# A change to a kernel

A Trainium2 kernel in Tile for eight cores. Each change is traced through the code before it is run; then its result is given, and at the end why.

## The inputs

From the reference program:

~~~python
kernel_name = 'mk_seq_preln_d1_jaxref_r8_cb554c'
~~~

The reference program's inputs, by name, type and shape, before any split over the cores:

~~~text
L0_attn_x: bfloat16 [4, 1024, 256]
L0_attn_W_attn: bfloat16 [256, 576]
L0_attn_W_out: bfloat16 [1024, 256]
L0_attn_b_out: bfloat16 [256]
L0_ffn_W_base: bfloat16 [256, 256]
L0_ffn_b_base: bfloat16 [256]
L0_ffn_A_s: bfloat16 [256, 16]
L0_ffn_B_s: bfloat16 [16, 256]
L0_ffn_A_r: bfloat16 [6, 256, 16]
L0_ffn_B_r: bfloat16 [6, 16, 256]
L0_ffn_W_router: bfloat16 [256, 6]
L0_ffn_b_router: bfloat16 [6]
~~~

## The kernel

This version passes the check below.

~~~python
from contextlib import ExitStack
import numpy as np
import ml_dtypes
import concourse.bass as bass
import concourse.tile as tile
from concourse import mybir
BF = mybir.dt.bfloat16
FH = mybir.dt.float16
F32 = mybir.dt.float32
U32 = mybir.dt.uint32
AF = mybir.ActivationFunctionType
OP = mybir.AluOpType
ET = mybir.EngineType
GROUPS = [list(range(8))]
LO, HI = 1e-28, 1e28
EPS = 1e-5
def input_shard_spec():
    return {"L0_attn_x": (("core_a", "core_b"), None, None)}
def _tables():
    pos = np.arange(1024, dtype=np.float64)
    inv = 1.0 / 10000.0 ** (np.arange(0, 16, 2, dtype=np.float64) / 16)
    ang = np.concatenate([pos[:, None] * inv, pos[:, None] * inv], axis=1).T
    sgn = np.where(np.arange(16) < 8, -1.0, 1.0)[:, None]
    c, s = np.cos(ang), np.sin(ang) * sgn
    tk = np.tile(np.concatenate([c, s, c, s], axis=0), (2, 1))
    tq = 0.25 * np.tile(np.concatenate([c, c, s, s], axis=0), (2, 1))
    tk = tk.reshape(128, 2, 512).transpose(1, 0, 2)
    tq = tq.reshape(128, 2, 512).transpose(1, 0, 2)
    return tk.astype(np.float16), tq.astype(np.float16)
def kernel(tc: tile.TileContext, ins: dict, outs: list) -> None:
    nc = tc.nc
    out = outs[0]
    x = ins["L0_attn_x"]
    tk_np, tq_np = _tables()
    tk_d = nc.inline_tensor(np.ascontiguousarray(tk_np), name="tk_tab")
    tq_d = nc.inline_tensor(np.ascontiguousarray(tq_np), name="tq_tab")
    idh_d = nc.inline_tensor(np.eye(128, dtype=np.float16), name="idh_tab")
    idb_d = nc.inline_tensor(np.eye(128, dtype=ml_dtypes.bfloat16), name="idb_tab")
    pid = nc.sync.partition_id()
    half = nc.sync.snap(pid % 2)
    other = nc.sync.snap(1 - half)
    with ExitStack() as es:
        cpool = es.enter_context(tc.sbuf_pool(name="const", bufs=1))
        wk = es.enter_context(tc.sbuf_pool(name="work", bufs=2))
        ppool = es.enter_context(tc.sbuf_pool(name="pp", bufs=14))
        ps_s = es.enter_context(tc.psum_pool(name="ps_s", bufs=2))
        ps_a = es.enter_context(tc.psum_pool(name="ps_a", bufs=1))
        ps_m = es.enter_context(tc.psum_pool(name="ps_m", bufs=2))
        nc.scalar.preload_act_table_set("natural_log_exp_and_others")
        x_sb = cpool.tile([128, 8, 256], BF, name="x_sb")
        tk = cpool.tile([128, 2, 512], FH, name="tk")
        tq = cpool.tile([128, 512], FH, name="tq")
        def load_x(a, b, h_, off):
            nc.sync.dma_start(out=x_sb[:, a:b, :], in_=x[0, bass.ds(h_ * 512 + off * 128, (b - a) * 128), :].rearrange("(t p) d -> p t d", p=128))
        wat = cpool.tile([128, 2, 576], BF, name="wat")
        wat_src = ins["L0_attn_W_attn"].rearrange("(c p) n -> p c n", p=128)
        nc.scalar.dma_start(out=wat[:, :, 0:320], in_=wat_src[:, :, 0:320])
        identh = cpool.tile([128, 128], FH, name="identh")
        nc.scalar.dma_start(out=identh[:], in_=idh_d[:, :])
        load_x(0, 2, half, 0)
        load_x(2, 4, half, 2)
        nc.sync.dma_start(out=tk[:, 0:1, :], in_=tk_d[bass.ds(half, 1), :, :].rearrange("o p n -> p o n"))
        nc.sync.dma_start(out=tq[:].unsqueeze(1), in_=tq_d[bass.ds(half, 1), :, :].rearrange("o p n -> p o n"))
        load_x(4, 8, other, 0)
        nc.sync.dma_start(out=tk[:, 1:2, :], in_=tk_d[bass.ds(other, 1), :, :].rearrange("o p n -> p o n"))
        nc.sync.dma_start(out=wat[:, :, 320:576], in_=wat_src[:, :, 320:576])
        ident = cpool.tile([128, 128], BF, name="ident")
        nc.sync.dma_start(out=ident[:], in_=idb_d[:, :])
        wout = cpool.tile([128, 2, 4, 256], BF, name="wout")
        wo_src = ins["L0_attn_W_out"].rearrange("(a j i e) n -> a j e i n", a=2, j=2, i=4)
        for gp in range(2):
            for j in range(2):
                nc.sync.dma_start(out=wout[64 * j:64 * j + 64, gp, :, :], in_=wo_src[gp, j])
        bo_bc = cpool.tile([128, 256], BF, name="bo_bc")
        nc.sync.dma_start(out=bo_bc[:], in_=ins["L0_attn_b_out"][:].unsqueeze(0).to_broadcast([128, 256]))
        bb_bc = cpool.tile([128, 256], BF, name="bb_bc")
        nc.sync.dma_start(out=bb_bc[:], in_=ins["L0_ffn_b_base"][:].unsqueeze(0).to_broadcast([128, 256]))
        br_bc = cpool.tile([128, 6], BF, name="br_bc")
        nc.sync.dma_start(out=br_bc[:], in_=ins["L0_ffn_b_router"][:].unsqueeze(0).to_broadcast([128, 6]))
        wbase = cpool.tile([128, 2, 256], BF, name="wbase")
        nc.sync.dma_start(out=wbase[:], in_=ins["L0_ffn_W_base"].rearrange("(c p) n -> p c n", p=128))
        acat = cpool.tile([128, 2, 120], BF, name="acat")
        bcat = cpool.tile([112, 256], BF, name="bcat")
        for c in range(2):
            nc.sync.dma_start(out=acat[:, c, 0:16], in_=ins["L0_ffn_A_s"][c * 128:(c + 1) * 128, :])
            nc.sync.dma_start(
                out=acat[:, c, 16:112].rearrange("p (e r) -> p e r", e=6),
                in_=ins["L0_ffn_A_r"][:, c * 128:(c + 1) * 128, :].rearrange("e p r -> p e r"))
            nc.sync.dma_start(out=acat[:, c, 112:118], in_=ins["L0_ffn_W_router"][c * 128:(c + 1) * 128, :])
        nc.sync.dma_start(out=bcat[0:16, :], in_=ins["L0_ffn_B_s"][:, :])
        nc.sync.dma_start(out=bcat[16:112, :], in_=ins["L0_ffn_B_r"].rearrange("e r d -> (e r) d"))
        zw = cpool.tile([128, 512], BF, name="zw")
        epst = cpool.tile([128, 2], F32, name="epst")
        negh = cpool.tile([128, 1], F32, name="negh")
        iota6 = cpool.tile([128, 6], F32, name="iota6")
        ones32 = cpool.tile([128, 128], F32, name="ones32")
        V_sb = cpool.tile([128, 8, 4, 65], BF, name="V_sb")
        lgs = [cpool.tile([128, 8], F32, name=f"lg{i}") for i in range(2)]
        w7s = [cpool.tile([128, 7], F32, name=f"w7{i}") for i in range(2)]
        wq = cpool.tile([128, 2, 4, 4, 2, 16], BF, name="wq")
        wkk = cpool.tile([128, 2, 4, 2, 16], BF, name="wkk")
        wqx = cpool.tile([128, 2, 4, 4, 4, 16], BF, name="wqx")
        wkx = cpool.tile([128, 2, 4, 4, 16], BF, name="wkx")
        KT = [cpool.tile([128, 1024], FH, name=f"KT{g}") for g in range(2)]
        QT = [cpool.tile([128, 4, 512], FH, name=f"QT{g}") for g in range(2)]
        xT = cpool.tile([128, 2, 1024], FH, name="xT")
        xn = cpool.tile([128, 8, 256], FH, name="xn")
        st = cpool.tile([128, 8, 6], F32, name="st")
        mv = cpool.tile([128, 8, 2], F32, name="mv")
        rstd = cpool.tile([128, 8], F32, name="rstd")
        nb = cpool.tile([128, 8], F32, name="nb")
        xb = cpool.tile([128, 4, 256], F32, name="xb")
        rall = cpool.tile([128, 4, 2, 2, 4], F32, name="rall")
        every = cpool.tile([128, 4, 8, 256], BF, name="every")
        ov = out.rearrange("b (h q p) d -> q p (b h) d", h=2, q=4)
        tkf = tk[:].rearrange("p a b -> p (a b)")
        def w_q(gp, c, i):
            return wqx[:, c, i, 2 * gp:2 * gp + 2, :, :].rearrange("p g b d -> p (g b d)")
        def w_k(gp, c):
            return wkx[:, c, 2 * gp:2 * gp + 2, :, :].rearrange("p g b d -> p (g b d)")
        def prep_k(c):
            ks = wat[:, c, 256:320].rearrange("p (g d) -> p g d", g=4)
            for b in range(2):
                nc.vector.tensor_copy(wkx[:, c, :, 2 * b, :], ks)
                nc.vector.tensor_copy(wkx[:, c, :, 2 * b + 1, 0:8], ks[:, :, 8:16])
                nc.vector.tensor_copy(wkx[:, c, :, 2 * b + 1, 8:16], ks[:, :, 0:8])
        def prep_q(eng, gp, c):
            qs = wat[:, c, 0:256].rearrange("p (g i d) -> p i g d", g=4, i=4)[:, :, 2 * gp:2 * gp + 2, :]
            gs = slice(2 * gp, 2 * gp + 2)
            for b in range(2):
                eng(wqx[:, c, :, gs, b, :], qs)
                eng(wqx[:, c, :, gs, 2 + b, 0:8], qs[:, :, :, 8:16])
                eng(wqx[:, c, :, gs, 2 + b, 8:16], qs[:, :, :, 0:8])
        def q_mm(gp, qc, pool, tag):
            pq = pool.tile([128, 4, 128], F32, name="pq", tag=tag)
            for i in range(4):
                for c in range(2):
                    nc.tensor.matmul(pq[:, i, :], lhsT=w_q(gp, c, i), rhs=xT[:, c, qc * 128:(qc + 1) * 128], start=(c == 0), stop=(c == 1))
            return pq
        def q_mul(pq, dst, qc):
            nc.vector.tensor_tensor(out=dst[:, :, qc * 128:(qc + 1) * 128], in0=pq[:],
                                    in1=tq[:, qc * 128:(qc + 1) * 128].unsqueeze(1).to_broadcast([128, 4, 128]), op=OP.mult)
        def q_chunk(gp, qc, dst=None):
            q_mul(q_mm(gp, qc, ps_m, "m"), dst or QT[gp], qc)
        def k_mm(gp, t0, n):
            w = n * 128
            pk = ps_m.tile([128, 512], F32, name="pk", tag="m")
            for c in range(2):
                nc.tensor.matmul(pk[:, 0:w], lhsT=w_k(gp, c), rhs=xT[:, c, t0 * 128:t0 * 128 + w], start=(c == 0), stop=(c == 1))
            return pk
        def k_mul(pk, dst, t0, n):
            w = n * 128
            nc.vector.tensor_tensor(out=dst[:, t0 * 128:t0 * 128 + w], in0=pk[:, 0:w], in1=tkf[:, t0 * 128:t0 * 128 + w], op=OP.mult)
        def k_chunk(gp, t0, n, dst=None):
            k_mul(k_mm(gp, t0, n), dst or KT[gp], t0, n)
        def v_chunk(t):
            pv = ps_m.tile([128, 2, 256], F32, name="pv", tag="m")
            for j in range(2):
                for c in range(2):
                    nc.tensor.matmul(pv[:, j, :], lhsT=xT[:, c, (t + j) * 128:(t + j + 1) * 128], rhs=wat[:, c, 320:576],
                                     start=(c == 0), stop=(c == 1))
            nc.vector.tensor_copy(V_sb[:, t:t + 2, :, 0:64], pv[:].rearrange("p j (g e) -> p j g e", g=4))
        def bn(t):
            nc.vector.bn_stats(st[:, t, :], x_sb[:, t, :])
            nc.vector.bn_aggr(mv[:, t, :], st[:, t, :])
        def rst(a, b):
            nc.scalar.activation(rstd[:, a:b], mv[:, a:b, 1], AF.Ln, bias=epst[:, 0:1])
            nc.scalar.activation(rstd[:, a:b], rstd[:, a:b], AF.Exp, scale=-0.5)
        def xn_dve(t):
            nc.vector.tensor_scalar(out=xn[:, t, :], in0=x_sb[:, t, :], scalar1=mv[:, t, 0:1], scalar2=rstd[:, t:t + 1],
                                    op0=OP.subtract, op1=OP.mult)
        def xn_pool(a, b):
            for t in range(a, b):
                nc.gpsimd.tensor_scalar(out=nb[:, t:t + 1], in0=mv[:, t, 0:1], scalar1=rstd[:, t:t + 1], scalar2=-1.0,
                                        op0=OP.mult, op1=OP.mult)
                nc.gpsimd.tensor_scalar(out=xn[:, t, :], in0=x_sb[:, t, :], scalar1=rstd[:, t:t + 1], scalar2=nb[:, t:t + 1],
                                        op0=OP.mult, op1=OP.add)
        def tr_x(t, n):
            pt = ps_m.tile([128, 2, 2, 128], FH, name="pt", tag="m")
            for k in range(n):
                for c in range(2):
                    nc.tensor.transpose(pt[:, c, k, :], xn[:, t + k, c * 128:(c + 1) * 128], identh[:])
            return pt
        def cp_x(eng, pt, t, n):
            eng(xT[:, :, t * 128:(t + n) * 128], pt[:, :, 0:n, :].rearrange("p c k q -> p c k q"))
        def scores(u):
            qc, gp, kt = u
            s = ps_s.tile([128, 2, 512], F32, name="s", tag="s")
            for j in range(2):
                nc.tensor.matmul(s[:, j, :], lhsT=KT[gp][64 * j:64 * j + 64, kt * 128:(kt + 1) * 128],
                                 rhs=QT[gp][64 * j:64 * j + 64, :, qc * 128:(qc + 1) * 128], start=True, stop=True)
            return s
        def expo(s):
            p = ppool.tile([128, 2, 4, 128], BF, name="p")
            nc.scalar.activation(p[:].rearrange("p j i q -> p j (i q)"), s[:], AF.Exp)
            return p
        def pv_mm(acc, p, u):
            qc, gp, kt = u
            for j in range(2):
                for i in range(4):
                    nc.tensor.matmul(acc[:, j, i * 65:(i + 1) * 65], lhsT=p[:, j, i, :], rhs=V_sb[:, kt, 2 * gp + j, :],
                                     start=(kt == 0 and i == 0), stop=(kt == 7 and i == 3), skip_group_check=True)
        def evac(acc, qc, gp):
            av = acc[:, :, 0:260].rearrange("p j (i e) -> p j i e", i=4)
            r = rall[:, qc, gp, :, :]
            nc.vector.reciprocal(r, av[:, :, :, 64])
            ctx = wk.tile([128, 4, 2, 64], BF, name="ctx", tag="ctx")
            nc.vector.tensor_tensor(out=ctx[:].rearrange("p i j e -> p j i e"), in0=av[:, :, :, 0:64],
                                    in1=r.unsqueeze(3).to_broadcast([128, 2, 4, 64]), op=OP.mult)
            return ctx
        def ctx_t(ctx):
            pc = ps_m.tile([128, 4, 128], BF, name="pc", tag="m")
            for i in range(4):
                nc.tensor.transpose(pc[:, i, :], ctx[:, i, :, :].rearrange("p j e -> p (j e)"), ident[:])
            ctxT = wk.tile([128, 4, 128], BF, name="ctxT", tag="ctxT", bufs=4)
            nc.vector.tensor_copy(ctxT[:], pc[:])
            return ctxT
        def tail(qc, cts, last, post):
            po = ps_m.tile([128, 256], F32, name="po", tag="m")
            for b in range(8):
                nc.tensor.matmul(po[:], lhsT=cts[b // 4][:, b % 4, :], rhs=wout[:, b // 4, b % 4, :], start=(b == 0), stop=(b == 7))
            h = wk.tile([128, 256], F32, name="h")
            hc = wk.tile([128, 256], BF, name="hc")
            rs = wk.tile([128, 1], F32, name="rs")
            s2 = wk.tile([128, 6], F32, name="s2")
            m2 = wk.tile([128, 2], F32, name="m2")
            nc.vector.tensor_tensor(out=h[:], in0=po[:], in1=xb[:, qc, :], op=OP.add)
            nc.vector.bn_stats(s2[:], h[:])
            nc.vector.bn_aggr(m2[:], s2[:])
            yield
            nc.vector.tensor_scalar(out=hc[:], in0=h[:], scalar1=m2[:, 0:1], scalar2=None, op0=OP.subtract)
            if last:
                nc.scalar.activation(rs[:], m2[:, 1:2], AF.Ln, bias=epst[:, 0:1])
                nc.scalar.activation(rs[:], rs[:], AF.Exp, scale=-0.5)
            else:
                ve = wk.tile([128, 1], F32, name="ve")
                nc.gpsimd.tensor_scalar(out=ve[:], in0=m2[:, 1:2], scalar1=1.0, scalar2=EPS, op0=OP.mult, op1=OP.add)
                nc.gpsimd.tensor_tensor(out=rs[:], in0=ve[:], in1=negh[:], op=OP.pow)
            h2 = wk.tile([128, 256], F32, name="h2")
            nc.gpsimd.tensor_tensor(out=h2[:], in0=h[:], in1=bb_bc[:], op=OP.add)
            yield
            px = ps_m.tile([128, 2, 128], BF, name="px", tag="m")
            for c in range(2):
                nc.tensor.transpose(px[:, c, :], hc[:, c * 128:(c + 1) * 128], ident[:])
            xt2 = wk.tile([128, 2, 128], BF, name="xt2")
            nc.vector.tensor_copy(xt2[:], px[:])
            yield
            ph = ps_m.tile([128, 120], F32, name="ph", tag="m")
            for c in range(2):
                nc.tensor.matmul(ph[:, 0:118], lhsT=xt2[:, c, :], rhs=acat[:, c, 0:118], start=(c == 0), stop=(c == 1))
            pf = ps_m.tile([128, 256], F32, name="pf", tag="m")
            for c in range(2):
                nc.tensor.matmul(pf[:], lhsT=xt2[:, c, :], rhs=wbase[:, c, :], start=(c == 0), stop=False)
            lg, w7 = lgs[qc % 2], w7s[qc % 2]
            nc.vector.scalar_tensor_tensor(out=lg[:, 0:6], in0=ph[:, 112:118], scalar=rs[:], in1=br_bc[:], op0=OP.mult, op1=OP.add)
            m8 = wk.tile([128, 8], F32, name="m8")
            nc.vector.max(m8[:], lg[:])
            d6 = wk.tile([128, 6], F32, name="d6")
            nc.vector.tensor_scalar(out=d6[:], in0=lg[:, 0:6], scalar1=m8[:, 0:1], scalar2=None, op0=OP.subtract)
            i8 = wk.tile([128, 8], U32, name="i8")
            nc.vector.max_index(i8[:], m8[:], lg[:])
            f2 = wk.tile([128, 2], F32, name="f2")
            nc.vector.tensor_copy(f2[:], i8[:, 0:2])
            oh = wk.tile([128, 6], F32, name="oh")
            nc.vector.tensor_scalar(out=oh[:], in0=iota6[:], scalar1=f2[:, 0:1], scalar2=None, op0=OP.is_equal)
            oh2 = wk.tile([128, 6], F32, name="oh2")
            nc.vector.scalar_tensor_tensor(out=oh2[:], in0=iota6[:], scalar=f2[:, 1:2], in1=oh[:], op0=OP.is_equal, op1=OP.add)
            yield
            e6 = wk.tile([128, 6], F32, name="e6")
            se = wk.tile([128, 1], F32, name="se")
            nc.scalar.activation(e6[:], d6[:], AF.Exp, accum_out=se[:])
            yield
            rse = wk.tile([128, 1], F32, name="rse")
            nc.vector.reciprocal(rse[:], se[:])
            nc.vector.scalar_tensor_tensor(out=w7[:, 1:7], in0=e6[:], scalar=rse[:], in1=oh2[:], op0=OP.mult, op1=OP.mult)
            hw = wk.tile([128, 112], BF, name="hw")
            nc.vector.tensor_tensor(out=hw[:].rearrange("p (e r) -> p e r", e=7), in0=ph[:, 0:112].rearrange("p (e r) -> p e r", e=7),
                                    in1=w7[:].unsqueeze(2).to_broadcast([128, 7, 16]), op=OP.mult)
            yield
            pw = ps_m.tile([128, 128], BF, name="pw", tag="m")
            nc.tensor.transpose(pw[0:112, :], hw[:], ident[:])
            hwT = wk.tile([112, 128], BF, name="hwT")
            nc.vector.tensor_copy(hwT[:], pw[0:112, :])
            yield
            nc.tensor.matmul(pf[:], lhsT=hwT[:], rhs=bcat[:], start=False, stop=True)
            mine = wk.tile([128, 256], BF, name="mine")
            nc.vector.scalar_tensor_tensor(out=mine[:], in0=pf[:], scalar=rs[:], in1=h2[:], op0=OP.mult, op1=OP.add)
            yield
            post(mine)
        def gather(qc, mine):
            ev = every[:, qc, :, :]
            with tc.collective(replica_groups=GROUPS, shared_outs=[ev], sems=1) as cc:
                (recv,) = cc.sems
                cc.remote_dma_broadcast_einops(ev, mine[:], remote_sem=recv, repeat="R p f -> S p R f")
                cc.wait_inc(recv, 16, acquire=[ev])
        def store(qc):
            nc.sync.dma_start(out=ov[qc], in_=every[:, qc, :, :])
        with tc.manual_schedule(engines={ET.PE, ET.Activation, ET.DVE, ET.Pool}):
            nc.vector.memset(zw[:], 0.0)
            nc.vector.memset(epst[:, 0:1], EPS)
            nc.vector.memset(negh[:], -0.5)
            for j in range(6):
                nc.vector.memset(iota6[:, j:j + 1], float(j))
            nc.gpsimd.memset(V_sb[:, :, :, 64:65], 1.0)
            for i in range(2):
                nc.vector.memset(lgs[i][:, 6:8], -3.0e38)
                nc.vector.memset(w7s[i][:, 0:1], 1.0)
            nc.vector.memset(ones32[:], 1.0)
            wps = ps_m.tile([128, 512], F32, name="wps", tag="m")
            for _ in range(11):
                nc.tensor.matmul(wps[:], lhsT=zw[:, 0:128], rhs=zw[:], start=True, stop=True)
            prep_k(0)
            prep_k(1)
            prep_q(nc.gpsimd.tensor_copy, 0, 0)
            prep_q(nc.gpsimd.tensor_copy, 0, 1)
            bn(0)
            bn(1)
            rst(0, 1)
            rst(1, 2)
            xn_dve(0)
            pt0 = tr_x(0, 1)
            cp_x(nc.scalar.copy, pt0, 0, 1)
            xn_dve(1)
            pt1 = tr_x(1, 1)
            cp_x(nc.scalar.copy, pt1, 1, 1)
            bn(2)
            bn(3)
            rst(2, 4)
            prep_q(nc.gpsimd.tensor_copy, 1, 0)
            xn_pool(2, 4)
            prep_q(nc.gpsimd.tensor_copy, 1, 1)
            pk = k_mm(0, 0, 1)
            pq = q_mm(0, 0, ps_s, "s")
            k_mul(pk, KT[0], 0, 1)
            pk = k_mm(0, 1, 1)
            q_mul(pq, QT[0], 0)
            k_mul(pk, KT[0], 1, 1)
            units = [(0, gp, 2 * a + b) for a in range(4) for gp in range(2) for b in range(2)]
            pvorder = [0, 1, 4, 5, 8, 9, 12, 13, 2, 3, 6, 7, 10, 11, 14, 15] + list(range(16, 64))
            units += [(qc, gp, kt) for qc in range(1, 4) for gp in range(2) for kt in range(8)]
            S, P = {}, {}
            ps_s.tile([128, 2, 512], F32, name="spad", tag="s") if False else None
            S[0] = scores(units[0])
            S[1] = scores(units[1])
            k_chunk(1, 0, 2)
            pt2 = tr_x(2, 2)
            cp_x(nc.vector.tensor_copy, pt2, 2, 2)
            q_chunk(1, 0)
            k_chunk(0, 2, 2)
            pts = {}
            before = {
                1: [lambda: bn(4), lambda: bn(5)],
                2: [lambda: v_chunk(0), lambda: bn(6), lambda: bn(7)],
                3: [lambda: rst(4, 8), lambda: xn_pool(4, 8), lambda: v_chunk(2)],
                4: [lambda: k_chunk(1, 2, 2)],
                5: [lambda: pts.update(a=tr_x(4, 2)), lambda: cp_x(nc.vector.tensor_copy, pts["a"], 4, 2)],
                6: [lambda: k_chunk(0, 4, 2)],
                7: [lambda: pts.update(b=tr_x(6, 2)), lambda: cp_x(nc.vector.tensor_copy, pts["b"], 6, 2)],
                8: [lambda: k_chunk(1, 4, 4)],
                9: [lambda: k_chunk(0, 6, 2)],
                10: [lambda: v_chunk(4)],
                11: [lambda: v_chunk(6)],
                12: [lambda: q_chunk(0, 1)],
                14: [lambda: q_chunk(1, 1)],
                16: [lambda: q_chunk(0, 2)],
                17: [lambda: q_chunk(1, 2)],
                18: [lambda: q_chunk(0, 3)],
                19: [lambda: q_chunk(1, 3)],
            }
            vready = {0: 3, 1: 3, 2: 4, 3: 4, 4: 11, 5: 11, 6: 12, 7: 12}
            for qc in range(4):
                nc.gpsimd.tensor_tensor(out=xb[:, qc, :], in0=x_sb[:, qc, :], in1=bo_bc[:], op=OP.add)
            tasks = []
            ctxs, cts = {}, {}
            state = {"hold": 0, "acc": None}
            def post(qc):
                def f(mine):
                    gather(qc, mine)
                    store(qc)
                return f
            def close(qc, gp):
                ctxs[gp] = evac(state["acc"], qc, gp)
                state["acc"] = None
                def run():
                    yield
                    cts[qc, gp] = ctx_t(ctxs[gp])
                    yield
                    if gp == 1:
                        yield from tail(qc, [cts[qc, 0], cts[qc, 1]], qc == 3, post(qc))
                tasks.append(run())
            def try_pv(u):
                if state["hold"] > 0 or not pvorder:
                    return False
                k = pvorder[0]
                if k not in P or (k < 16 and u < vready[units[k][2]]):
                    return False
                pvorder.pop(0)
                qc, gp, kt = units[k]
                if kt == 0:
                    state["acc"] = ps_a.tile([128, 2, 512], F32, name="acc", tag="acc")
                pv_mm(state["acc"], P.pop(k), units[k])
                if kt == 7:
                    close(qc, gp)
                    state["hold"] = 2
                return True
            def step_tasks():
                for t in list(tasks):
                    try:
                        next(t)
                    except StopIteration:
                        tasks.remove(t)
            for u in range(64):
                P[u] = expo(S.pop(u))
                for f in before.get(u, []):
                    f()
                if u + 2 < 64:
                    S[u + 2] = scores(units[u + 2])
                if state["hold"] > 0:
                    state["hold"] -= 1
                if try_pv(u) and len(P) > 1:
                    try_pv(u)
                step_tasks()
            while pvorder or tasks:
                state["hold"] = 0
                while try_pv(99):
                    pass
                step_tasks()
~~~

## The check

Each version is built for the chip and then run in the instruction-level simulator with its race detector on. The run must end, and the outputs must be finite and agree with the reference within bounds. A version can fail by a data race, a semaphore race, a deadlock, NaN or inf, wrong values, a read of memory that it has not written, or a refusal by the build. The simulator fills memory that was never written with NaN and refuses most reads of bytes that still belong to an earlier tile. Tile gives a tile its slot at its first write; tiles of one tag take their slots in the order in which the code first writes them, while other ready work may be reordered; a deadlock over slots is found when the kernel is built.

## Change 1, to the kernel above

~~~diff
--- before.py
+++ after.py
@@ -22,10 +22,10 @@
     ang = np.concatenate([pos[:, None] * inv, pos[:, None] * inv], axis=1).T
     sgn = np.where(np.arange(16) < 8, -1.0, 1.0)[:, None]
     c, s = np.cos(ang), np.sin(ang) * sgn
-    tk = np.tile(np.concatenate([c, s, c, s], axis=0), (2, 1))
-    tq = 0.25 * np.tile(np.concatenate([c, c, s, s], axis=0), (2, 1))
-    tk = tk.reshape(128, 2, 512).transpose(1, 0, 2)
+    tq = 0.25 * np.tile(np.concatenate([c, s], axis=0), (4, 1))
     tq = tq.reshape(128, 2, 512).transpose(1, 0, 2)
+    tk = np.stack([np.tile(c, (8, 1)).reshape(128, 8, 128), np.tile(s, (8, 1)).reshape(128, 8, 128)], axis=2)
+    tk = tk.reshape(128, 2, 1024).transpose(1, 0, 2)
     return tk.astype(np.float16), tq.astype(np.float16)
 def kernel(tc: tile.TileContext, ins: dict, outs: list) -> None:
     nc = tc.nc
@@ -48,7 +48,7 @@
         ps_m = es.enter_context(tc.psum_pool(name="ps_m", bufs=2))
         nc.scalar.preload_act_table_set("natural_log_exp_and_others")
         x_sb = cpool.tile([128, 8, 256], BF, name="x_sb")
-        tk = cpool.tile([128, 2, 512], FH, name="tk")
+        tk = cpool.tile([128, 2, 4, 2, 128], FH, name="tk")
         tq = cpool.tile([128, 512], FH, name="tq")
         def load_x(a, b, h_, off):
             nc.sync.dma_start(out=x_sb[:, a:b, :], in_=x[0, bass.ds(h_ * 512 + off * 128, (b - a) * 128), :].rearrange("(t p) d -> p t d", p=128))
@@ -59,10 +59,10 @@
         nc.scalar.dma_start(out=identh[:], in_=idh_d[:, :])
         load_x(0, 2, half, 0)
         load_x(2, 4, half, 2)
-        nc.sync.dma_start(out=tk[:, 0:1, :], in_=tk_d[bass.ds(half, 1), :, :].rearrange("o p n -> p o n"))
+        nc.sync.dma_start(out=tk[:, 0, :, :, :].rearrange("p a b n -> p (a b n)").unsqueeze(1), in_=tk_d[bass.ds(half, 1), :, :].rearrange("o p n -> p o n"))
         nc.sync.dma_start(out=tq[:].unsqueeze(1), in_=tq_d[bass.ds(half, 1), :, :].rearrange("o p n -> p o n"))
         load_x(4, 8, other, 0)
-        nc.sync.dma_start(out=tk[:, 1:2, :], in_=tk_d[bass.ds(other, 1), :, :].rearrange("o p n -> p o n"))
+        nc.sync.dma_start(out=tk[:, 1, :, :, :].rearrange("p a b n -> p (a b n)").unsqueeze(1), in_=tk_d[bass.ds(other, 1), :, :].rearrange("o p n -> p o n"))
         nc.sync.dma_start(out=wat[:, :, 320:576], in_=wat_src[:, :, 320:576])
         ident = cpool.tile([128, 128], BF, name="ident")
         nc.sync.dma_start(out=ident[:], in_=idb_d[:, :])
@@ -97,12 +97,10 @@
         V_sb = cpool.tile([128, 8, 4, 65], BF, name="V_sb")
         lgs = [cpool.tile([128, 8], F32, name=f"lg{i}") for i in range(2)]
         w7s = [cpool.tile([128, 7], F32, name=f"w7{i}") for i in range(2)]
-        wq = cpool.tile([128, 2, 4, 4, 2, 16], BF, name="wq")
-        wkk = cpool.tile([128, 2, 4, 2, 16], BF, name="wkk")
-        wqx = cpool.tile([128, 2, 4, 4, 4, 16], BF, name="wqx")
-        wkx = cpool.tile([128, 2, 4, 4, 16], BF, name="wkx")
-        KT = [cpool.tile([128, 1024], FH, name=f"KT{g}") for g in range(2)]
-        QT = [cpool.tile([128, 4, 512], FH, name=f"QT{g}") for g in range(2)]
+        wqx = cpool.tile([128, 2, 4, 4, 2, 16], BF, name="wqx")
+        wkx = cpool.tile([128, 2, 2, 4, 2, 16], BF, name="wkx")
+        KT = cpool.tile([128, 1024], FH, name="KT")
+        QT = cpool.tile([128, 4, 512], FH, name="QT")
         xT = cpool.tile([128, 2, 1024], FH, name="xT")
         xn = cpool.tile([128, 8, 256], FH, name="xn")
         st = cpool.tile([128, 8, 6], F32, name="st")
@@ -113,46 +111,44 @@
         rall = cpool.tile([128, 4, 2, 2, 4], F32, name="rall")
         every = cpool.tile([128, 4, 8, 256], BF, name="every")
         ov = out.rearrange("b (h q p) d -> q p (b h) d", h=2, q=4)
-        tkf = tk[:].rearrange("p a b -> p (a b)")
-        def w_q(gp, c, i):
-            return wqx[:, c, i, 2 * gp:2 * gp + 2, :, :].rearrange("p g b d -> p (g b d)")
-        def w_k(gp, c):
-            return wkx[:, c, 2 * gp:2 * gp + 2, :, :].rearrange("p g b d -> p (g b d)")
+        tkf = tk[:].rearrange("p h t b n -> p (h t) b n")
         def prep_k(c):
             ks = wat[:, c, 256:320].rearrange("p (g d) -> p g d", g=4)
             for b in range(2):
-                nc.vector.tensor_copy(wkx[:, c, :, 2 * b, :], ks)
-                nc.vector.tensor_copy(wkx[:, c, :, 2 * b + 1, 0:8], ks[:, :, 8:16])
-                nc.vector.tensor_copy(wkx[:, c, :, 2 * b + 1, 8:16], ks[:, :, 0:8])
-        def prep_q(eng, gp, c):
-            qs = wat[:, c, 0:256].rearrange("p (g i d) -> p i g d", g=4, i=4)[:, :, 2 * gp:2 * gp + 2, :]
-            gs = slice(2 * gp, 2 * gp + 2)
-            for b in range(2):
-                eng(wqx[:, c, :, gs, b, :], qs)
-                eng(wqx[:, c, :, gs, 2 + b, 0:8], qs[:, :, :, 8:16])
-                eng(wqx[:, c, :, gs, 2 + b, 8:16], qs[:, :, :, 0:8])
-        def q_mm(gp, qc, pool, tag):
+                nc.vector.tensor_copy(wkx[:, c, 0, :, b, :], ks)
+                nc.vector.tensor_copy(wkx[:, c, 1, :, b, 0:8], ks[:, :, 8:16])
+                nc.vector.tensor_copy(wkx[:, c, 1, :, b, 8:16], ks[:, :, 0:8])
+        def prep_q(eng, c):
+            qs = wat[:, c, 0:256].rearrange("p (g i d) -> p i g d", g=4, i=4)
+            eng(wqx[:, c, :, :, 0, :], qs)
+            eng(wqx[:, c, :, :, 1, 0:8], qs[:, :, :, 8:16])
+            eng(wqx[:, c, :, :, 1, 8:16], qs[:, :, :, 0:8])
+        def q_mm(qc, pool, tag):
             pq = pool.tile([128, 4, 128], F32, name="pq", tag=tag)
             for i in range(4):
                 for c in range(2):
-                    nc.tensor.matmul(pq[:, i, :], lhsT=w_q(gp, c, i), rhs=xT[:, c, qc * 128:(qc + 1) * 128], start=(c == 0), stop=(c == 1))
+                    nc.tensor.matmul(pq[:, i, :], lhsT=wqx[:, c, i, :, :, :].rearrange("p g b d -> p (g b d)"),
+                                     rhs=xT[:, c, qc * 128:(qc + 1) * 128], start=(c == 0), stop=(c == 1))
             return pq
         def q_mul(pq, dst, qc):
             nc.vector.tensor_tensor(out=dst[:, :, qc * 128:(qc + 1) * 128], in0=pq[:],
                                     in1=tq[:, qc * 128:(qc + 1) * 128].unsqueeze(1).to_broadcast([128, 4, 128]), op=OP.mult)
-        def q_chunk(gp, qc, dst=None):
-            q_mul(q_mm(gp, qc, ps_m, "m"), dst or QT[gp], qc)
-        def k_mm(gp, t0, n):
-            w = n * 128
-            pk = ps_m.tile([128, 512], F32, name="pk", tag="m")
-            for c in range(2):
-                nc.tensor.matmul(pk[:, 0:w], lhsT=w_k(gp, c), rhs=xT[:, c, t0 * 128:t0 * 128 + w], start=(c == 0), stop=(c == 1))
+        def q_chunk(qc):
+            q_mul(q_mm(qc, ps_m, "m"), QT, qc)
+        def k_mm(t0, n):
+            pk = ps_m.tile([128, 2, 2, 128], F32, name="pk", tag="m")
+            for b in range(2):
+                for c in range(2):
+                    nc.tensor.matmul(pk[:, 0:n, b, :], lhsT=wkx[:, c, b, :, :, :].rearrange("p g r d -> p (g r d)"),
+                                     rhs=xT[:, c, t0 * 128:(t0 + n) * 128], start=(c == 0), stop=(c == 1))
             return pk
         def k_mul(pk, dst, t0, n):
-            w = n * 128
-            nc.vector.tensor_tensor(out=dst[:, t0 * 128:t0 * 128 + w], in0=pk[:, 0:w], in1=tkf[:, t0 * 128:t0 * 128 + w], op=OP.mult)
-        def k_chunk(gp, t0, n, dst=None):
-            k_mul(k_mm(gp, t0, n), dst or KT[gp], t0, n)
+            kr = wk.tile([128, 2, 2, 128], FH, name="kr", tag="kr")
+            nc.vector.tensor_tensor(out=kr[:, 0:n, :, :], in0=pk[:, 0:n, :, :], in1=tkf[:, t0:t0 + n, :, :], op=OP.mult)
+            nc.vector.tensor_tensor(out=dst[:, t0 * 128:(t0 + n) * 128].rearrange("p (t q) -> p t q", t=n), in0=kr[:, 0:n, 0, :],
+                                    in1=kr[:, 0:n, 1, :], op=OP.add)
+        def k_chunk(t0, n):
+            k_mul(k_mm(t0, n), KT, t0, n)
         def v_chunk(t):
             pv = ps_m.tile([128, 2, 256], F32, name="pv", tag="m")
             for j in range(2):
@@ -187,8 +183,9 @@
             qc, gp, kt = u
             s = ps_s.tile([128, 2, 512], F32, name="s", tag="s")
             for j in range(2):
-                nc.tensor.matmul(s[:, j, :], lhsT=KT[gp][64 * j:64 * j + 64, kt * 128:(kt + 1) * 128],
-                                 rhs=QT[gp][64 * j:64 * j + 64, :, qc * 128:(qc + 1) * 128], start=True, stop=True)
+                r = 32 * (2 * gp + j)
+                nc.tensor.matmul(s[:, j, :], lhsT=KT[r:r + 32, kt * 128:(kt + 1) * 128],
+                                 rhs=QT[r:r + 32, :, qc * 128:(qc + 1) * 128], start=True, stop=True, tile_position=(r, 0))
             return s
         def expo(s):
             p = ppool.tile([128, 2, 4, 128], BF, name="p")
@@ -248,9 +245,6 @@
             ph = ps_m.tile([128, 120], F32, name="ph", tag="m")
             for c in range(2):
                 nc.tensor.matmul(ph[:, 0:118], lhsT=xt2[:, c, :], rhs=acat[:, c, 0:118], start=(c == 0), stop=(c == 1))
-            pf = ps_m.tile([128, 256], F32, name="pf", tag="m")
-            for c in range(2):
-                nc.tensor.matmul(pf[:], lhsT=xt2[:, c, :], rhs=wbase[:, c, :], start=(c == 0), stop=False)
             lg, w7 = lgs[qc % 2], w7s[qc % 2]
             nc.vector.scalar_tensor_tensor(out=lg[:, 0:6], in0=ph[:, 112:118], scalar=rs[:], in1=br_bc[:], op0=OP.mult, op1=OP.add)
             m8 = wk.tile([128, 8], F32, name="m8")
@@ -282,6 +276,9 @@
             hwT = wk.tile([112, 128], BF, name="hwT")
             nc.vector.tensor_copy(hwT[:], pw[0:112, :])
             yield
+            pf = ps_m.tile([128, 256], F32, name="pf", tag="m")
+            for c in range(2):
+                nc.tensor.matmul(pf[:], lhsT=xt2[:, c, :], rhs=wbase[:, c, :], start=(c == 0), stop=False)
             nc.tensor.matmul(pf[:], lhsT=hwT[:], rhs=bcat[:], start=False, stop=True)
             mine = wk.tile([128, 256], BF, name="mine")
             nc.vector.scalar_tensor_tensor(out=mine[:], in0=pf[:], scalar=rs[:], in1=h2[:], op0=OP.mult, op1=OP.add)
@@ -311,8 +308,8 @@
                 nc.tensor.matmul(wps[:], lhsT=zw[:, 0:128], rhs=zw[:], start=True, stop=True)
             prep_k(0)
             prep_k(1)
-            prep_q(nc.gpsimd.tensor_copy, 0, 0)
-            prep_q(nc.gpsimd.tensor_copy, 0, 1)
+            prep_q(nc.gpsimd.tensor_copy, 0)
+            prep_q(nc.gpsimd.tensor_copy, 1)
             bn(0)
             bn(1)
             rst(0, 1)
@@ -326,48 +323,39 @@
             bn(2)
             bn(3)
             rst(2, 4)
-            prep_q(nc.gpsimd.tensor_copy, 1, 0)
             xn_pool(2, 4)
-            prep_q(nc.gpsimd.tensor_copy, 1, 1)
-            pk = k_mm(0, 0, 1)
-            pq = q_mm(0, 0, ps_s, "s")
-            k_mul(pk, KT[0], 0, 1)
-            pk = k_mm(0, 1, 1)
-            q_mul(pq, QT[0], 0)
-            k_mul(pk, KT[0], 1, 1)
-            units = [(0, gp, 2 * a + b) for a in range(4) for gp in range(2) for b in range(2)]
-            pvorder = [0, 1, 4, 5, 8, 9, 12, 13, 2, 3, 6, 7, 10, 11, 14, 15] + list(range(16, 64))
+            pk = k_mm(0, 1)
+            pq = q_mm(0, ps_a, "acc")
+            k_mul(pk, KT, 0, 1)
+            pk = k_mm(1, 1)
+            q_mul(pq, QT, 0)
+            k_mul(pk, KT, 1, 1)
+            units = [(0, gp, kt) for kt in range(8) for gp in range(2)]
+            pvorder = list(range(0, 16, 2)) + list(range(1, 16, 2)) + list(range(16, 64))
             units += [(qc, gp, kt) for qc in range(1, 4) for gp in range(2) for kt in range(8)]
             S, P = {}, {}
-            ps_s.tile([128, 2, 512], F32, name="spad", tag="s") if False else None
             S[0] = scores(units[0])
             S[1] = scores(units[1])
-            k_chunk(1, 0, 2)
             pt2 = tr_x(2, 2)
             cp_x(nc.vector.tensor_copy, pt2, 2, 2)
-            q_chunk(1, 0)
-            k_chunk(0, 2, 2)
+            k_chunk(2, 2)
             pts = {}
             before = {
-                1: [lambda: bn(4), lambda: bn(5)],
+                1: [lambda: bn(4), lambda: bn(5), lambda: rst(4, 6), lambda: xn_pool(4, 6)],
                 2: [lambda: v_chunk(0), lambda: bn(6), lambda: bn(7)],
-                3: [lambda: rst(4, 8), lambda: xn_pool(4, 8), lambda: v_chunk(2)],
-                4: [lambda: k_chunk(1, 2, 2)],
-                5: [lambda: pts.update(a=tr_x(4, 2)), lambda: cp_x(nc.vector.tensor_copy, pts["a"], 4, 2)],
-                6: [lambda: k_chunk(0, 4, 2)],
+                3: [lambda: rst(6, 8), lambda: xn_pool(6, 8)],
+                4: [lambda: pts.update(a=tr_x(4, 2)), lambda: cp_x(nc.vector.tensor_copy, pts["a"], 4, 2)],
+                5: [lambda: v_chunk(2)],
+                6: [lambda: k_chunk(4, 2)],
                 7: [lambda: pts.update(b=tr_x(6, 2)), lambda: cp_x(nc.vector.tensor_copy, pts["b"], 6, 2)],
-                8: [lambda: k_chunk(1, 4, 4)],
-                9: [lambda: k_chunk(0, 6, 2)],
+                8: [lambda: k_chunk(6, 2)],
                 10: [lambda: v_chunk(4)],
                 11: [lambda: v_chunk(6)],
-                12: [lambda: q_chunk(0, 1)],
-                14: [lambda: q_chunk(1, 1)],
-                16: [lambda: q_chunk(0, 2)],
-                17: [lambda: q_chunk(1, 2)],
-                18: [lambda: q_chunk(0, 3)],
-                19: [lambda: q_chunk(1, 3)],
+                12: [lambda: q_chunk(1)],
+                14: [lambda: q_chunk(2)],
+                16: [lambda: q_chunk(3)],
             }
-            vready = {0: 3, 1: 3, 2: 4, 3: 4, 4: 11, 5: 11, 6: 12, 7: 12}
+            vready = {0: 3, 1: 3, 2: 6, 3: 6, 4: 11, 5: 11, 6: 12, 7: 12}
             for qc in range(4):
                 nc.gpsimd.tensor_tensor(out=xb[:, qc, :], in0=x_sb[:, qc, :], in1=bo_bc[:], op=OP.add)
             tasks = []
~~~

### Trace

1. The diff in order.
- `_tables`: `tk` becomes [2,128,1024], cos and sin interleaved per 128-token tile. `tq` becomes four repeats of [c, s].
- Tile `tk` becomes [128,2,4,2,128], with two changed DMAs.
- `wq`, `wkk` go; `wqx` shrinks to [128,2,4,4,2,16]; `wkx` becomes [128,2,2,4,2,16]; `KT`, `QT` become single tiles.
- `prep_k`, `prep_q`, `q_mm` and `k_mm` are re-indexed. `k_mul` gains `kr` (tag "kr") and a second DVE op.
- `scores` uses 32-row operands with `tile_position=(r, 0)`.
- In `tail`, the `pf` tile and its two matmuls move two segments past the `hw` step.
- Start-up: `pq` moves from `ps_s` to `ps_a` tag "acc". `units`, `pvorder`, `before`, `vready` are rewritten.

2. Algebra. Formerly 64 rows held K·c, Kswap·s, K·c, Kswap·s against Qc, Qc, Qswap·s, Qswap·s. Now `KT` holds K·c + Kswap·s twice (r = 0, 1), and `QT` holds Qc then Qswap·s. The 32-row dot product is Krot·Qc + Krot·Qswap·s, the same four products. The signs stay in `s`, and 0.25 stays in `tq`. The values agree up to rounding.

3. Row layout. `wqx[:, c, i, :, :, :]` flattens (g b d) into 4·2·16 = 128 columns, so row 32g+16b+d. `tq` tiled (4,1) has c at 32g+0..15 and s at 32g+16..31: a match. `wkx[:, c, b]` flattens (g r d) into the same 128 columns, with b = 0 plain and b = 1 swapped. `np.tile(c, (8, 1))` repeats the 16 rows over all 128. `r = 32 * (2 * gp + j)` selects group 2gp+j, which matches `V_sb[:, kt, 2 * gp + j, :]`.

4. Table layout. `np.stack(..., axis=2)` gives [128,8,2,128]; reshaped to [128,2,1024], half h holds tiles 4h..4h+3, each with cos then sin. Both DMA sides are [128,1,1024] fp16. In `tkf` the merge (h t) has strides 1024 and 256, and 4·256 = 1024, so it is regular. Local tiles 0..3 are `half`, 4..7 `other`, as for `load_x`. Consistent.

5. `k_mm`. `pk` is 2·2·128·4 = 2048 bytes, one bank. For n=2 the output `pk[:, 0:n, b, :]` is two runs of 128 with a step of 256, all inside the bank; the moving operand has 256 columns. Does `start` for b=1 damage b=0? Under the Trainium skill's PSUM page, a starting matmul clears bits and leaves data. The b=0 group has ended after c=1, so nothing later accumulates there. b=1, c=1 finds its own bits set by c=0. Closed. The non-contiguous output costs speed only.

6. `k_mul`. The first op has one PSUM input and one SBUF input and writes fp16 SBUF. The second has two SBUF inputs, both starting at partition 0, so the quadrant warning does not apply. For n=1 the slice `kr[:, 0:1]` is fully written before its read. Tile orders the DVE write and read of `kr`; two slots serve one engine in order.

7. `scores`. K=32, M=128, N=512. The operands start at partition 0, 32, 64 or 96 and the position row equals it; the output starts at partition 0, hence column 0. That is the TensorE page's rule. Can two row tiles write one bank at once? j=0 and j=1 go to the two banks of `s` (2·512·4 = 4 KiB). A later unit on the same slot writes only after `expo` has read both banks, which needs both matmuls complete. Even at the change from gp=0 to gp=1 an ACT read stands between. Full-height `pq` no longer shares `ps_s`. No overlap is left.

8. PSUM space: 2·2 banks `ps_s`, 2 `ps_a`, 2 `ps_m`, eight in all, unchanged. `pq` takes the "acc" slot, and `q_mul(pq, QT, 0)` releases it on DVE long before the first `pv_mm` at u=3. No cycle.

9. Readiness of K and Q. `before[u]` runs ahead of `scores(units[u + 2])`.
- S[0], S[1] use kt=0, written by the first `k_mul`. S[2] at u=0 uses kt=1, also done.
- S[4] at u=2 needs kt=2: `k_chunk(2, 2)` precedes the loop.
- S[8] at u=6 needs kt=4: `k_chunk(4, 2)` is at u=6, after the u=4 transposes.
- S[12] at u=10 needs kt=6: `k_chunk(6, 2)` at u=8, after `xT` at u=7.
- S[16] at u=14 needs qc=1: done at 12. S[32] at u=30 needs qc=2 and S[48] needs qc=3: done at 14 and 16.

10. Readiness of V and norms. `v_chunk(0)`, `(2)`, `(4)`, `(6)` run at u=2, 5, 10, 11; `vready` is 3, 6, 11, 12. `rst(4, 6)` follows `bn(4)`, `bn(5)` at u=1; `rst(6, 8)` at u=3 follows `bn(6)`, `bn(7)` at u=2. `xn_pool` precedes each `tr_x` in the loop. All writers come first.

11. `P` slots, by hand.
- u=3: units 0, 2 pop. u=6: 4, 6. At u=11 eight are live and 8, 10 pop. u=12: 12. u=14: 14 closes (0,0) with hold=2.
- u=16: nine live, the peak; 1, 3 pop. u=17: 5, 7. u=18: 9, 11. u=19: 13, 15 close (0,1).
Nine is below 14. The (0,1) accumulator opens at u=16, after the evacuation queued at u=14.

12. Does the `ps_m` pair deadlock now that `pf` is late? For qc=0 the task steps are: u=20 `pc`, 21 `po`, 23 `px`, 24 `ph`, 25 `e6`, 26 `hw`, 27 `pw`, 28 `pf`. The next close (1,0) falls at u=24, so its `pc` arises at u=25 with only `ph` held; `pc` takes the slot freed by `px`, and its copy to `ctxT` releases it. `pw` follows `hw`, which releases `ph`. `before` ends at u=16.

13. Later trips: (1,1) closes at u=32, so `ph` is live from 37 to 39 and `pf` comes at 41; (2,0) closes at u=40 and its `pc` follows `mine` in step 41. Qc=2 repeats this eight-unit pattern. Qc=3 ends in the drain loop with one tail. Two `ph` are never live together.

14. Moved `pf`. The order is c=0 with `start`, c=1, then `hwT` with `stop`, one bank, no other group in it. `xt2` is read four segments later than before; it has two slots and the next tail's `xt2` is 13 units away (u=23, 36). Safe.

15. SBUF: `tk` grows 2 KiB and `kr` adds 2 KiB over two slots, while the removed weights and second `KT`, `QT` give back more. No space fault. The collective code is untouched.

16. Weighing. No fault is found in layout, order, slots or flags. The riskiest new access is the row-tiled `scores` at partition 96, closed by `tile_position=(r, 0)` matching `KT[r:r + 32, ...]` and by separate banks `s[:, j, :]`. What remains is a builder objection to that operand form, which no printed line supports. The forecast is a pass.

Verdict before the run: it passes the check (chance of passing: 86 in 100).

### Result

The version passed the check.

## Why change 1 passed

A near version deadlocked:

~~~text
concourse.bass_interp.DeadlockException: Deadlock detected!
Tile pc_802 (needed by I-803, InstMatmult from kernel.py::211) is waiting for a slot of tag 'm' of pool 'ps_m' (bufs=2); all of that tag's slots are held by pf_778, ph_775.
If the tiles on a line above must be live at the same time, raise bufs= for their tag or give some of them another tag.
Core 0, ins I-804, InstMatmult from kernel.py::211 deadlocked waiting for instruction I-803, InstMatmult from kernel.py::211 to start in instruction I-804
Core 0, ins I-805, InstMatmult from kernel.py::211 deadlocked waiting for instruction I-804, InstMatmult from kernel.py::211 to start in instruction I-805
[cut]
~~~

From that version to this one:

~~~diff
--- before.py
+++ after.py
@@ -246,7 +246,4 @@
             for c in range(2):
                 nc.tensor.matmul(ph[:, 0:118], lhsT=xt2[:, c, :], rhs=acat[:, c, 0:118], start=(c == 0), stop=(c == 1))
-            pf = ps_m.tile([128, 256], F32, name="pf", tag="m")
-            for c in range(2):
-                nc.tensor.matmul(pf[:], lhsT=xt2[:, c, :], rhs=wbase[:, c, :], start=(c == 0), stop=False)
             lg, w7 = lgs[qc % 2], w7s[qc % 2]
             nc.vector.scalar_tensor_tensor(out=lg[:, 0:6], in0=ph[:, 112:118], scalar=rs[:], in1=br_bc[:], op0=OP.mult, op1=OP.add)
@@ -280,4 +277,7 @@
             nc.vector.tensor_copy(hwT[:], pw[0:112, :])
             yield
+            pf = ps_m.tile([128, 256], F32, name="pf", tag="m")
+            for c in range(2):
+                nc.tensor.matmul(pf[:], lhsT=xt2[:, c, :], rhs=wbase[:, c, :], start=(c == 0), stop=False)
             nc.tensor.matmul(pf[:], lhsT=hwT[:], rhs=bcat[:], start=False, stop=True)
             mine = wk.tile([128, 256], BF, name="mine")
~~~

The place most likely to break is tag "m" of `ps_m`, which has two slots.

By hand count, `close(0, 1)` runs at u=19, so that tail writes `ph` at u=24 and reads it last in the `hw` multiply at u=26. `close(1, 0)` runs at u=24, so its `pc` is first written at u=25, between the two.

In the near version `pf` was first written beside `ph`, and both slots were full at u=25. The message names both holders: `pc_802` waits while the slots "are held by pf_778, ph_775". The cycle likely runs as follows. The `ctxT` copy, issued on the Vector engine before `hw`, needs `pc`; `pc` needs a slot; `ph` is released only by `hw`, and `pf` only after the later `hwT` matmul and `mine`. The message does not name the trip.

Now `pf = ps_m.tile(...)` stands after the `hwT` copy, so at u=25 only `ph` is held and `pc` has a slot.

The kernel before the change also opened `pf` beside `ph`. There the counted closes are u=18 and u=24, so `hw` and `pc` both fall at u=25, and the older tail steps first. The new unit order removed that protection.

The rule, that a tile takes its slot at its first write, is given by the check.

The trace in hindsight. The forecast was right. Step 12 decided it: it put `pc` of (1, 0) at u=25 "with only `ph` held", and the recount agrees (`ph` at 24, `hw` at 26, `pf` at 28). Step 13's later trips also agree: `ph` at 37, `hw` at 39, `pf` and then `pc` at 41.

Step 16 names the row-tiled `scores` as the riskiest access, while the near run broke at the slots of step 12.

The pass settles the doubt left in step 16 about the builder accepting that operand form, and the space question of step 15. It does not settle the row tiles on a chip.

To carry over. When a change reorders work feeding interleaved tasks that share a two-slot PSUM tag, recount on which trip each task first writes and last reads its tiles, and check that no third tile is first written while two are still waiting on later-issued readers.
